# Global attention, window attention and gated convolution over two images

A Trainium2 kernel in Tile, and a series of changes to it. Each change is traced through the code, then its result is given.

The kernel projects q, k and v to DRAM tiles, and `pipeline` then walks 1024 slots (b, c, g, m), where `scores` fills PSUM on TensorE, ScalarE takes the exponentials into "e" tiles, and `products` accumulates into the tile in the single "av" slot while VectorE adds the exponentials into "sum" tiles. When a chunk ends, actions are queued in `later` by slot number: `denominators`, the reciprocal of `inv`, a DRAM round trip through `inv_s` into `rd`, the multiply of `f`, and the append of a `stage` generator. `run_stages` steps the front generator on every fourth slot; a stage does the fusion projection and window attention and stores its rows into `x_s`. In the last chunk `convolve` starts loading rows and weights, and it does the convolutions and the final gating after the slot loop. Under `tc.manual_schedule()` each engine keeps the order of the code, and Tile adds the semaphore waits for tracked accesses and pool slots.

## The inputs

The reference program's inputs, by name, type and shape:

~~~text
x: float32 [2, 256, 64, 64]
L0_conv_mask: float32 [2, 1, 32, 32]
L0_conv_Wq: float32 [256, 256]
L0_conv_bq: float32 [256]
L0_conv_Wk: float32 [256, 256]
L0_conv_bk: float32 [256]
L0_conv_Wv: float32 [256, 256]
L0_conv_bv: float32 [256]
L0_conv_Wf: float32 [256, 512]
L0_conv_bf: float32 [256]
L1_conv_qkv_w: float32 [256, 768]
L1_conv_qkv_b: float32 [768]
L1_conv_out_w: float32 [256, 256]
L1_conv_out_b: float32 [256]
L1_conv_ca_w1: float32 [256, 64]
L1_conv_ca_b1: float32 [64]
L1_conv_ca_w2: float32 [64, 256]
L1_conv_ca_b2: float32 [256]
L1_conv_sa_w1: float32 [64, 4, 7, 7]
L1_conv_sa_b1: float32 [64]
L1_conv_bn1_g: float32 [64]
L1_conv_bn1_b: float32 [64]
L1_conv_bn1_m: float32 [64]
L1_conv_bn1_v: float32 [64]
L1_conv_sa_w2: float32 [256, 1, 7, 7]
L1_conv_sa_b2: float32 [256]
L1_conv_bn2_g: float32 [256]
L1_conv_bn2_b: float32 [256]
L1_conv_bn2_m: float32 [256]
L1_conv_bn2_v: float32 [256]
~~~

## The kernel

This version passes the check below. Parts that the changes do not touch are left out, as marked.

~~~python
import math
from collections import deque
from contextlib import ExitStack
import concourse.bass as bass
import concourse.tile as tile
from concourse import mybir
from concourse.masks import make_identity
from concourse._compat import with_exitstack
F32 = mybir.dt.float32
I32 = mybir.dt.int32
AF = mybir.ActivationFunctionType
ALU = mybir.AluOpType
AX = mybir.AxisListType
PSUM = bass.MemoryType.PSUM
B, C, H, W = 2, 256, 64, 64
N = H * W
P = 128
KC = C // P
CH = 512
NCHUNK = N // CH
HEADS0, HD0 = 8, 32
NPAIR = HEADS0 // 2
HG = 4
NMB = N // P
PB = 4
NPIECE = NMB // PB
AHEAD = 2
EB = 8
DN = 8
EARLY = 8
HEADS1, HD1 = 4, 64
WS = 8
NW = W // WS
CR = 64
KS, PAD = 7, 3
WP = W + 2 * PAD
RB = 30
BLOCKS = ((0, 0, 24), (17, 24, 40), (34, 40, 64))
HALVES = (slice(0, 64), slice(64, 128))
NG = C // 4
UG = 4
UQ = UG // 4
NU = NG // UG
UW = UG * KS
EPS = 1e-5
ROOM = 4 * len(BLOCKS) * UG * WP
SCALE0 = 1.0 / math.sqrt(HD0)
SAFE = 60.0
@with_exitstack
def conv_seq_kernel(ctx: ExitStack, tc: tile.TileContext, a, out):
    nc = tc.nc
    const = ctx.enter_context(tc.tile_pool(name="const", bufs=1))
    dram = ctx.enter_context(tc.tile_pool(name="dram", bufs=1, space=bass.MemoryType.DRAM))
    psum = ctx.enter_context(ExitStack())
    ps = {}
    def psum_layout(name, pairs, ones):
        psum.close()
        for k, n in (("pair", pairs), ("one", ones)):
            ps[k] = psum.enter_context(
                tc.tile_pool(name=f"ps{name}{k}", bufs=n, space=PSUM)
            )
    def psum2(name):
        return ps["pair"].tile([P, 2, CH], F32, tag="s", name=name)
    def psum1(name):
        return ps["one"].tile([P, CH], F32, tag="h", name=name)
    psum_layout("0", 3, 2)
    ident = const.tile([P, P], F32, name="ident")
    make_identity(nc, ident)
    ones = const.tile([P, P], F32, name="ones")
    nc.gpsimd.memset(ones, 1.0)
    headsum = const.tile([P, 32], F32, name="headsum")
    nc.gpsimd.memset(headsum, 0.0)
    for j in range(HG):
        nc.gpsimd.memset(headsum[32 * j : 32 * j + 32, j : j + 1], 1.0)
    keysum = const.tile([P, HEADS0, 4, HEADS0], F32, name="keysum")
    nc.gpsimd.memset(keysum, 0.0)
    for h in range(HEADS0):
        nc.gpsimd.memset(keysum[:, h, :, h : h + 1], 1.0)
    xo = const.tile([P, KC, WS, WP], F32, name="xo")
    nc.gpsimd.memset(xo, 0.0)
    cbias1 = const.tile([P, NU], F32, name="cbias1")
    q_s = {
        (b, c): dram.tile([P, KC * CH], F32, name=f"qs_{b}_{c}")
        for b in range(B)
        for c in range(NCHUNK)
    }
    inv_s = {
        (b, c): dram.tile([HG, KC, 4, P], F32, name=f"invs_{b}_{c}")
        for b in range(B)
        for c in range(NCHUNK)
    }
    mask_s = dram.tile([B, NCHUNK, CH], F32, name="masks")
    x_s = dram.tile([B, len(BLOCKS), P, NG, WP], F32, name="xs")
    w_s = dram.tile([NU, P, 2 * 32 * UW], F32, name="ws")
    k_s, v_s = (
        {
            (b, g, p): dram.tile([P, PB * P], F32, name=f"{n}s_{b}_{g}_{p}")
# ... lines 98 to 104 left out
    def weight(name, shape, src):
        t = const.tile(shape, F32, name=name)
        pending.append((t, src))
        return t
    wf = weight("WfT", [P, 2 * KC, C], a["WfT"].rearrange("(k p) o -> p k o", p=P))
# ... lines 110 to 117 left out
    cb1 = const.tile([P, 1], F32, name="ca_b1")
    cw2 = const.tile([P, C], F32, name="ca_w2")
    for h in range(2):
        pending.append((cb1[64 * h : 64 * h + 64], a["ca_b1"]))
        pending.append((cw2[64 * h : 64 * h + 64], a["ca_w2"]))
    zero_s = dram.tile([P, 2 * 32 * UW], F32, name="zeros")
    r1_s = dram.tile([32 + 4, NU, UW], F32, name="r1s")
    r2_s = dram.tile([32 + 4, NU, 4, UW // 4], F32, name="r2s")
    def prepare(mk, cwp):
        h2 = H // 2
        m3s, mhs = [], []
        for b in range(B):
            m3 = mk.tile([h2, 3, h2 + 2], F32, tag="m3", name=f"m3_{b}")
# ... lines 131 to 137 left out
            nc.gpsimd.dma_start(m3[h2 - 1 : h2, 2, 1 : h2 + 1], a["mask"][b][h2 - 1 : h2, :])
            m3s.append(m3)
        rows = 32 + 4
        bn1 = cwp.tile([rows, NG, 5], F32, name="bn1")
        nc.gpsimd.dma_start(
            bn1, a["bn1"].rearrange("g s o -> (g s o)").partition_broadcast(rows)
        )
        raw1 = cwp.tile([rows, NG, KS], F32, name="raw1")
# ... lines 146 to 149 left out
        bj = cwp.tile([P, NU, 5], F32, name="bj")
# ... lines 151 to 153 left out
        bn2 = cwp.tile([rows, 2, 16, 10], F32, name="bn2")
# ... lines 155 to 163 left out
        raw2 = cwp.tile([rows, 16, 4, KS], F32, name="raw2")
# ... lines 165 to 170 left out
        m1 = cwp.tile([rows, NG, KS], F32, name="m1")
        nc.gpsimd.memset(m1, 0.0)
        m2 = cwp.tile([rows, NU, 4, UQ, KS], F32, name="m2")
        nc.gpsimd.memset(m2, 0.0)
        zero = cwp.tile([P, 2 * 32 * UW], F32, name="zero")
        nc.gpsimd.memset(zero, 0.0)
        for b in range(B):
            for n, r in ((0, 0), (len(BLOCKS) - 1, 31)):
                for q in range(4):
                    nc.gpsimd.dma_start(
# ... lines 181 to 184 left out
        for b, m3 in enumerate(m3s):
            nc.vector.tensor_copy(m3[:, :, 0:1], m3[:, :, 1:2])
            nc.vector.tensor_copy(m3[:, :, h2 + 1 : h2 + 2], m3[:, :, h2 : h2 + 1])
            mid = mk.tile([h2, h2 + 2], F32, tag="mid", name=f"mid_{b}")
            nc.vector.tensor_scalar_mul(mid, m3[:, 1], 0.75)
            mv = mk.tile([h2, 2, h2 + 2], F32, tag="mv", name=f"mv_{b}")
            mh = mk.tile([h2, 2, h2, 2], F32, tag="mh", name=f"mh_{b}")
            for o in range(2):
                nc.vector.scalar_tensor_tensor(
                    mv[:, o], m3[:, 2 * o], 0.25, mid, ALU.mult, ALU.add
                )
            m75 = mk.tile([h2, 2, h2], F32, tag="m75", name=f"m75_{b}")
            nc.vector.tensor_scalar_mul(m75, mv[:, :, 1 : h2 + 1], 0.75)
            for o in range(2):
                nc.vector.scalar_tensor_tensor(
                    mh[:, :, :, o], mv[:, :, 2 * o : 2 * o + h2], 0.25, m75, ALU.mult, ALU.add
                )
            for c in range(NCHUNK):
                dst = mask_s[b, c].rearrange("(w r o x) -> o r w x", w=NW, r=4, o=2)
                for o in range(2):
                    nc.gpsimd.dma_start(
                        dst[o],
                        mh[4 * c : 4 * c + 4, o].rearrange("p (w x) t -> p w (x t)", w=NW),
                    )
# ... lines 209 to 222 left out
        ):
            g, beta, mean, var, cbias = (t[:, :, i] for i in range(5))
            sc, sh = (cwp.tile(list(g.shape), F32, name=name + i) for i in ("_sc", "_sh"))
# ... lines 226 to 270 left out
        yield
    def spread(row, n):
        f = row.shape[-1]
        return row.rearrange("p u f -> u p f").to_broadcast([NU, n, f])
# ... lines 275 to 303 left out
    nm = const.tile([P, B * NCHUNK], F32, name="nm")
    flag = const.tile([1, 1], I32, name="flag")
    warm = const.tile([1, 1], F32, name="warm")
    with (
        tc.tile_pool(name="mk", bufs=2) as mk,
        tc.tile_pool(name="w0", bufs=1) as w0,
        tc.tile_pool(name="st0", bufs=2) as st0,
        tc.tile_pool(name="x0", bufs=1) as x0,
        tc.tile_pool(name="cw", bufs=1) as cwp,
        tc.manual_schedule(),
    ):
        wqk = []
        for n in ("WqT", "WkT", "WvT"):
            t = w0.tile([P, KC, C], F32, name=n)
# ... lines 318 to 321 left out
        for n in ("bq", "bk"):
            t = w0.tile([P, KC], F32, name=n)
# ... lines 324 to 329 left out
        def load_chunk():
            if len(xs0) == len(chunks):
                return
            b, c = chunks[len(xs0)]
            x = x0.tile([P, KC, CH], F32, name=f"x0_{b}_{c}")
            src = a["x"][b].rearrange("(k p) h w -> p k (h w)", p=P)
            nc.sync.dma_start(x, src[:, :, c * CH : (c + 1) * CH])
            xs0.append(x)
        def norms(i, tops):
            s = psum1(f"nrm_{i}")
            for n in range(2 * KC):
                s_ = s[32 * n : 32 * n + 32, 0 : CH // 4]
                nc.tensor.matmul(s_, headsum, tops[:, n, :], start=True, stop=True)
            nc.vector.tensor_reduce(nm[:, i : i + 1], s[:, 0 : CH // 4], AX.X, ALU.max)
# ... lines 344 to 348 left out
        for i, (b, c) in enumerate(chunks):
            load_chunk()
            x = xs0[i]
            sq = st0.tile([P, 2 * KC, CH], F32, tag="sq", name=f"sq_{b}_{c}")
            tops = st0.tile([P, 2 * KC, CH // 4], F32, tag="top4", name=f"top4_{b}_{c}")
            for n, w in (("q", wq), ("k", wk)):
# ... lines 355 to 367 left out
                t = st0.tile([P, KC, CH], F32, tag=n, name=f"{n}st_{b}_{c}")
                bt = bias["b" + n]
                for g in range(KC):
                    nc.scalar.activation(
                        t[:, g, :], s[:, g, :], AF.Identity, bias=bt[:, g : g + 1]
                    )
                nc.scalar.activation(sq[:, 0:KC] if n == "q" else sq[:, KC:], t, AF.Square)
                if n == "q":
                    nc.sync.dma_start(q_s[b, c], t.rearrange("p g n -> p (g n)"))
                else:
                    for g in range(KC):
                        nc.sync.dma_start(k_s[b, g, c], t[:, g, :])
# ... lines 380 to 389 left out
        top = w0.tile([P, 1], F32, name="top")
        for i, (b, c) in enumerate(chunks):
# ... lines 392 to 402 left out
            v = st0.tile([P, KC, 4, P], F32, tag="v", name=f"vst_{b}_{c}")
# ... lines 404 to 409 left out
            if i == 0:
                norms(len(chunks) - 1, last)
                nc.vector.tensor_reduce(top, nm, AX.X, ALU.max)
            elif i == 1:
                nc.tensor.matmul(row[0:1, 0:P], top, ident, start=True, stop=True)
                qk2 = w0.tile([1, 2], F32, name="qk2")
# ... lines 416 to 418 left out
                prod = w0.tile([1, 1], F32, name="prod")
# ... lines 420 to 436 left out
    psum.close()
    def by_columns(out, weights, x, start, stop):
        for o in range(0, weights.shape[-1], 32):
            nc.tensor.matmul(
                out[o : o + 32], weights[:, o : o + 32], x, start=start, stop=stop
            )
    def pipeline(arm, shifted, pools):
        fp, xpool, gp, wp, avp, ctx_conv = pools
        cpool = ctx_conv.enter_context(tc.tile_pool(name=f"conv{arm}", bufs=1))
        ep = ctx_conv.enter_context(tc.tile_pool(name=f"e{arm}", bufs=EB))
        att = ExitStack()
        kvp = att.enter_context(tc.tile_pool(name=f"kv{arm}", bufs=AHEAD + 1))
        qp = att.enter_context(tc.tile_pool(name=f"q{arm}", bufs=2))
        psum_layout(f"att{arm}", 2, 3)
        slots = [
            (b, c, g, m)
            for b in range(B)
            for c in range(NCHUNK)
            for g in range(KC)
            for m in range(NMB)
        ]
        kts, vts, qts, xts, fts, mts = {}, {}, {}, {}, {}, {}
        es, acc, first, totals = {}, {}, {}, {}
        now = [0]
        later = deque()
        stages = deque()
        def at(delay, action):
            later.append((now[0] + delay, action))
        def load_piece(n):
            if n * PB >= len(slots):
                return
            b, c, g, m = slots[n * PB]
            p = m // PB
            nm_ = f"{arm}_{b}_{c}_{g}_{p}"
            k = kvp.tile([P, PB * P], F32, tag="k", name=f"k{nm_}")
            nc.sync.dma_start(k, k_s[b, g, p])
            v = kvp.tile([P, PB, P], F32, tag="v", name=f"v{nm_}")
            nc.sync.dma_start(v, v_s[b, g, p].rearrange("p (m d) -> p m d", m=PB))
            kts[b, c, g, p], vts[b, c, g, p] = k, v
        def load_q(b, c):
            q = qp.tile([P, KC, CH], F32, tag="q", name=f"q{arm}_{b}_{c}")
            nc.sync.dma_start(q, q_s[b, c].rearrange("p (g n) -> p g n", g=KC))
            qts[b, c] = q
        def load_x(b, c):
            x = xpool.tile([P, KC, CH], F32, tag="x", name=f"x{arm}_{b}_{c}")
            src = a["x"][b].rearrange("(k p) h w -> p k (h w)", p=P)
            nc.sync.dma_start(x, src[:, :, c * CH : (c + 1) * CH])
            xts[b, c] = x
            mc = gp.tile([P, CH], F32, tag="mc", name=f"mc{arm}_{b}_{c}")
            nc.sync.dma_start(mc, mask_s[b, c].partition_broadcast(P))
            mts[b, c] = mc
        def row_max(b, c, g):
            q = qts[b, c]
            mx = gp.tile([P, 4, HG, NCHUNK], F32, tag="mx", name=f"mx{arm}_{b}_{c}_{g}")
            for p in range(NPIECE):
                k = kvp.tile([P, PB * P], F32, tag="k", name=f"kx{arm}_{b}_{c}_{g}_{p}")
# ... lines 493 to 509 left out
            neg = gp.tile([P, 4, HG], F32, tag="neg", name=f"neg{arm}_{b}_{c}_{g}")
            nc.vector.tensor_reduce(neg, mx, AX.X, ALU.max, negate=True)
            rows = gp.tile([P, CH], F32, tag="rows", name=f"rows{arm}_{b}_{c}_{g}")
            for j in range(HG):
                s = psum2(f"sh{arm}_{b}_{c}_{g}_{j}")
                r = slice(32 * j, 32 * j + 1)
                for nb in range(4):
# ... lines 517 to 522 left out
                    )
                nc.vector.tensor_copy(rows[r, :], s[r, 0, :])
            return rows
        shift = [None]
        def scores(i):
            b, c, g, m = slots[i]
            if shifted and m == 0:
                shift[0] = row_max(b, c, g)
            k, q = kts[b, c, g, m // PB], qts[b, c]
            cols = slice((m % PB) * P, (m % PB + 1) * P)
            one, pair = psum1(f"s{arm}_{i}_0"), psum2(f"s{arm}_{i}_1")
            last = psum1(f"s{arm}_{i}_2")
            heads = [one, pair[:, 0, :], pair[:, 1, :], last]
            parts = [(one, 0), (pair, slice(1, 3)), (last, 3)]
            for j in range(HG):
                r = slice(32 * j, 32 * j + 32)
                for o in HALVES:
                    nc.tensor.matmul(
                        heads[j][o], k[r, cols][:, o], q[r, g, :], start=True, stop=not shifted
                    )
            if shifted:
                for j in range(HG):
                    r = slice(32 * j, 32 * j + 1)
                    for o in HALVES:
                        nc.tensor.matmul(
                            heads[j][o], ones[r, o], shift[0][r, :], start=False, stop=True
                        )
            e = es[i] = ep.tile([P, HG, CH], F32, tag="e", name=f"e{arm}_{i}")
            def exp(tile, h):
                nc.scalar.activation(e[:, h, :], tile, AF.Exp, scale=SCALE0)
            for part in parts[:-1]:
                exp(*part)
            return lambda: exp(*parts[-1])
        def products(i):
            b, c, g, m = slots[i]
            chains = 1 if (b, c) == (B - 1, NCHUNK - 1) else 2
            if m == 0:
                acc[0] = avp.tile([P, CH], F32, tag="av", name=f"av{arm}_{i}")
                acc[1] = ep.tile([P, HG, CH], F32, tag="sum", name=f"sum{arm}_{i}", bufs=3)
                totals[b, c, g] = acc[1]
                if chains == 2:
                    room = cpool.tile([P, ROOM], F32, tag="room", name=f"odd{arm}_{i}")
                    acc[2] = room[:, 0 : HG * CH].rearrange("p (h n) -> p h n", h=HG)
            av = acc[0]
            e, v = es[i], vts[b, c, g, m // PB]
            start, stop = m == 0, m == NMB - 1
            for j in range(HG):
                r = slice(32 * j, 32 * j + 32)
                nc.tensor.matmul(av[r, :], v[:, m % PB, r], e[:, j, :], start=start, stop=stop)
            e = es.pop(i)
            if m < chains:
                first[m] = e
            else:
                total = acc[1 + m % chains]
                nc.vector.tensor_add(total, first.pop(m % chains, total), e)
            if stop and chains == 2:
                nc.vector.tensor_add(acc[1], acc[1], acc[2])
            if stop:
                if g == 0:
                    fts[b, c] = fp.tile([P, KC, CH], F32, tag="f", name=f"f{arm}_{b}_{c}")
                f = fts[b, c]
                nc.scalar.copy(f[:, g, :], av)
                if g == 0:
                    return
                both = [totals.pop((b, c, gg)) for gg in range(KC)]
                inv = fp.tile([P, P], F32, tag="inv", name=f"inv{arm}_{i}")
                rd = fp.tile([P, KC, 4, P], F32, tag="rd", name=f"rd{arm}_{i}")
                def denominators():
                    s = psum2(f"dn{arm}_{i}")
                    for h in range(HEADS0):
                        for q in range(4):
                            r = slice(32 * q, 32 * q + 32)
                            nc.tensor.matmul(
                                s[r, 0, 0:P],
                                keysum[:, h].rearrange("p i h -> p (i h)"),
                                both[h // HG][:, h % HG, q * P : (q + 1) * P],
                                start=(h == 0),
                                stop=(h == HEADS0 - 1),
                            )
                    nc.scalar.copy(inv, s[:, 0, 0:P])
                def store_inv(engines):
                    for q in range(4):
                        engines[q % len(engines)].dma_start(
                            inv_s[b, c][:, :, q].rearrange("h g n -> g h n"),
                            inv[32 * q : 32 * q + HEADS0],
                        )
                def spread(engines):
                    for h in range(HG):
                        engines[h % len(engines)].dma_start(
                            rd[32 * h : 32 * h + 32].rearrange("p g q n -> p (g q n)"),
                            inv_s[b, c][h].rearrange("g q n -> (g q n)").partition_broadcast(32),
                        )
                late = EB + 1 if (b, c) == (0, 0) else 0
                at(DN, denominators)
                at(DN + 1, lambda: nc.vector.reciprocal(inv, inv))
                queues = (nc.gpsimd,)
                if (b, c) == (B - 1, NCHUNK - 1):
                    queues = (nc.sync, nc.gpsimd)
                at(DN + 1, lambda: store_inv(queues))
                at(DN + 1, lambda: spread(queues))
                at(DN + 7 + late, lambda: nc.vector.tensor_mul(f, f, rd.rearrange("p g q n -> p g (q n)")))
        def stage(b, c):
            x, f = xts.pop((b, c)), fts.pop((b, c))
            tag = f"{arm}_{b}_{c}"
            mc = mts.pop((b, c))
            s = psum2(f"hy{tag}")
            t = gp.tile([P, KC, CH], F32, tag="t", name=f"t{tag}")
            x1 = gp.tile([P, KC, CH], F32, tag="x1", name=f"x1{tag}")
            xw = [x[:, kc, :].rearrange("p (r w c) -> p w r c", r=WS, w=NW) for kc in range(KC)]
            for half in range(2):
                for oc in range(KC):
                    for kc in range(KC * half, KC * half + KC):
                        by_columns(
                            s[:, oc, :],
                            wf[:, kc, oc * P : (oc + 1) * P],
                            f[:, kc - KC, :] if half else xw[kc],
                            start=(kc == 0),
                            stop=(kc == 2 * KC - 1),
# ... lines 641 to 645 left out
            for oc in range(KC):
# ... lines 647 to 652 left out
                )
            nxt = (b, c + 1) if c + 1 < NCHUNK else (b + 1, 0)
            if nxt[0] < B:
                load_x(*nxt)
# ... lines 657 to 669 left out
            gt = gp.tile([P, half], F32, tag="g", name=f"g{tag}")
# ... lines 671 to 683 left out
            t = gp.tile([P, KC, CH], F32, tag="t", name=f"sg{tag}")
# ... lines 685 to 692 left out
            u = wp.tile([P, KC, CH], F32, tag="u", name=f"u{tag}")
            nc.vector.scalar_tensor_tensor(u, t, 1.0, x1, ALU.add, ALU.mult)
            yield True
            qks, es_, mxs, sums = [], [], [], []
# ... lines 697 to 709 left out
            def project_out(hc, s):
                qk = wp.tile([P, 2, CH], F32, tag=f"qk{hc}", name=f"qk{tag}_{hc}")
                for j in range(2):
                    n = KC * j + hc
                    nc.scalar.activation(
                        qk[:, j, :],
                        s[:, j, :],
                        AF.Identity,
                        bias=bqkv[:, n : n + 1],
                        scale=0.5 * HD1**-0.5 if j == 0 else 0.5,
                    )
                qks.append(qk)
            def window_scores(hc):
                qk = qks[hc]
# ... lines 724 to 737 left out
                e = wp.tile([P, 8, 64], F32, tag=f"ew{hc}", name=f"ew{tag}_{hc}")
# ... lines 739 to 741 left out
                mx = gp.tile([P, 8], F32, tag=f"mxw{hc}", name=f"mxw{tag}_{hc}")
                nc.vector.tensor_reduce(mx, e, AX.X, ALU.max, negate=True)
                es_.append(e)
                mxs.append(mx)
            def window_exp(hc):
                e, mx = es_[hc], mxs[hc]
                rs = gp.tile([P, 8], F32, tag=f"rsw{hc}", name=f"rsw{tag}_{hc}")
                for n in range(8):
                    nc.scalar.activation(
                        e[:, n, :],
                        e[:, n, :],
                        AF.Exp,
                        bias=mx[:, n : n + 1],
                        accum_out=rs[:, n : n + 1],
                    )
                sums.append(rs)
            def normalise(hc):
                e, rs = es_[hc], sums[hc]
                nc.vector.reciprocal(rs, rs)
                nc.vector.tensor_mul(e, e, rs.unsqueeze(2).to_broadcast([P, 8, 64]))
            project_out(0, project(0))
# ... lines 763 to 772 left out
            v = wp.tile([P, 4, C], F32, tag="vw", name=f"vw{tag}")
# ... lines 774 to 805 left out
            pt = wp.tile([P, 2, 2, KC, 2, 64], F32, tag="pt", name=f"pt{tag}")
# ... lines 807 to 824 left out
            for kc in range(KC):
                ot = wp.tile([P, CH], F32, tag=f"ew{kc}", name=f"ot{tag}_{kc}")
                ots.append(ot)
                nc.scalar.activation(
                    ot.rearrange("p (t w q) -> p w t q", t=4, w=2),
# ... lines 830 to 835 left out
            y = gp.tile([P, KC, CH], F32, tag="t", name=f"y{tag}")
# ... lines 837 to 848 left out
            for oc in range(KC):
# ... lines 850 to 853 left out
                )
                for n, (x0, _, _) in enumerate(BLOCKS):
                    r0, r1 = max(WS * c, x0 - 1), min(WS * c + WS, x0 + 31)
                    if r0 >= r1:
                        continue
                    for h in range(2):
                        q = 2 * oc + h
                        p = 32 * q + 1 - x0
                        eng = nc.sync if h == 1 and (b, c) == (B - 1, NCHUNK - 1) else nc.gpsimd
                        eng.dma_start(
                            x_s[b, n, p + r0 : p + r1].rearrange("r g w -> g r w"),
                            xo[64 * h : 64 * h + 64, oc, r0 - WS * c : r1 - WS * c, :],
                        )
        items = [(u, (0,)) for u in range(EARLY)] + [(u, (1,)) for u in range(2, EARLY)]
        items += [(u, (0, 1)) for u in range(EARLY, NU)] + [(1, (1,)), (0, (1,))]
        staged, held = [], deque()
        def convolve():
            nb = len(BLOCKS)
            early, xcs, ycs = [], [], []
            room = cpool.tile([P, ROOM], F32, tag="room", name=f"xe{arm}")
            room = room.rearrange("p (k n g w) -> p k n g w", k=4, n=nb, g=UG)
            for k in range(4):
                early.append(room[:, k])
            for k in range(2):
                t = cpool.tile([P, B * nb, WP], F32, name=f"yc{arm}{k}")
                nc.gpsimd.memset(t, 0.0)
                ycs.append(t)
            xs, ws, ys = {}, {}, {}
            weights = deque([*range(1, NU), 1])
            dst = out.rearrange("b (g i) r w -> b i r g w", i=4)
            def load_w(u):
                if u >= NU:
                    return
                n = 2 * 32 * UW
                if u == 0:
                    t = cpool.tile([P, n], F32, name=f"w{arm}{u}")
                else:
                    t = ep.tile([P, HG, CH], F32, tag="e", name=f"w{arm}{u}")
                    t = t.rearrange("p h n -> p (h n)")[:, 0:n]
                nc.sync.dma_start(t, w_s[u])
                ws[u] = t
            def load_x(k):
                u, images = items[k]
                x = xs[k] = early[k % 4] if k < EARLY else xcs[k % 4]
                for i, b in enumerate(images):
                    nc.sync.dma_start(
                        x[:, nb * i : nb * i + nb].rearrange("p n g w -> p n (g w)"),
                        x_s[b, :, :, UG * u : UG * u + UG, :].rearrange("n p g w -> p n (g w)"),
                    )
            def load_rows(k):
                while len(xs) < min(k + 1, len(items)) and (
                    staged or B - 1 not in items[len(xs)][1]
                ):
                    load_x(len(xs))
            def conv1(k):
                if k >= len(items):
                    return
                u, images = items[k]
                n = nb * len(images)
                w = ws[u][:, 0 : 32 * UW].rearrange("p (m g d) -> p g d m", g=UG, d=KS)
                s = psum1(f"c1{arm}{k}")
                for d in range(KS):
# ... lines 916 to 930 left out
            def conv2(k):
                u, images = items[k]
                n = nb * len(images)
                y = ys.pop(k)
                w = ws[u][:, 32 * UW :].rearrange("p (m d) -> p d m", d=KS)
                tiles = [psum2(f"c2{arm}{k}_{hh}") for hh in range(2)]
                for d in range(KS):
# ... lines 938 to 948 left out
                for m in range(len(images)):
                    z = pool.tile([P, 4, nb * W], F32, tag="z", name=f"z{arm}{k}_{m}", bufs=4)
# ... lines 951 to 957 left out
                    nc.scalar.activation(z, z, AF.Copy, bias=0.25, scale=0.25)
                    zs.append(z.rearrange("p j (n x) -> p j n x", x=W))
                while held:
                    held.popleft()()
                return zs
            def gate(k, zs):
                u, images = items[k]
                for m, b in enumerate(images):
                    z = zs[m]
                    x = xs[k][:, nb * m : nb * m + nb, :, PAD : PAD + W]
                    nc.vector.tensor_mul(z, z, x.rearrange("p n g x -> p g n x"))
                    engines = (nc.gpsimd, nc.sync)
                    if k >= len(items) - 2:
                        engines = (nc.scalar, nc.sync)
                    elif staged and k < EARLY:
                        engines = (nc.gpsimd, nc.scalar)
                    stores = 0
                    for n, (x0, r0, r1) in enumerate(BLOCKS):
                        for i in range(4):
                            p = 32 * i + 1 - x0
                            stores += 1
                            args = (
                                dst[b, i, r0:r1, UG * u : UG * u + UG, :],
                                z[p + r0 : p + r1, :, n, :],
                            )
                            eng = engines[stores % len(engines)]
                            if eng is nc.scalar:
                                held.append(lambda a=args: nc.scalar.dma_start(*a))
                            else:
                                eng.dma_start(*args)
                if k == len(items) - 1:
                    while held:
                        held.popleft()()
            def more():
                if staged and not xcs:
                    for n in range(3):
                        t = ep.tile([P, HG, CH], F32, tag="sum", name=f"xl{arm}{n}", bufs=3)
                        t = t.rearrange("p h n -> p (h n)")[:, 0 : B * nb * UG * WP]
                        xcs.append(t.rearrange("p (n g w) -> p n g w", n=B * nb, g=UG, w=WP))
                    xcs.append(pool.tile([P, B * nb, UG, WP], F32, name=f"xl{arm}3"))
                    load_rows(EARLY + 3)
                return bool(xcs)
            load_rows(3)
            load_w(0)
            pool = yield
            for _ in range(4):
                load_w(weights.popleft())
            conv1(0)
            yield
            for k, (u, images) in enumerate(items):
                while len(xs) <= k + 1 < len(items):
                    if not more():
                        yield
# ... lines 1011 to 1016 left out
                gate(k, z)
                if xcs or k + 4 < EARLY:
                    load_rows(k + 4)
                if weights and (weights[0] <= 1 + EB or k >= EARLY):
                    load_w(weights.popleft())
        def run_later():
            for _ in range(len(later)):
                due, action = later.popleft()
                if due <= now[0]:
                    action()
                else:
                    later.append((due, action))
        def run_stages():
            while stages:
                waits = next(stages[0], stages)
                if waits is not stages:
                    return waits
                stages.popleft()
        banded = bands()
        nc.scalar.activation(warm, ones[0:1, 0:1], AF.Exp)
        load_q(0, 0)
        for n in range(AHEAD):
            load_piece(n)
        load_x(0, 0)
        for i in range(2):
            scores(i)()
        for i, (b, c, g, m) in enumerate(slots):
            now[0] = i
            if (b, c, g, m) == (B - 1, NCHUNK - 1, 0, 12):
                for _ in banded:
                    pass
                conv = convolve()
                next(conv)
            if m % PB == 0:
                load_piece(i // PB + AHEAD)
            if g == KC - 1 and m == 0:
                nxt = (b, c + 1) if c + 1 < NCHUNK else (b + 1, 0)
                if nxt[0] < B:
                    load_q(*nxt)
            rest = scores(i + 2) if i + 2 < len(slots) else None
            products(i)
            if rest:
                rest()
            if g == KC - 1 and m == NMB - 1:
                late = EB + 5 if (b, c) == (0, 0) else 0
                at(DN + 8 + late, lambda b=b, c=c: stages.append(stage(b, c)))
            run_later()
            if i % 5 == 1:
                next(banded, None)
            if i % 4 == 0:
                run_stages()
        psum.close()
        att.close()
        psum_layout(f"conv{arm}", 3, 1)
        conv.send(att.enter_context(tc.tile_pool(name=f"late{arm}", bufs=1)))
        next(conv)
        while later:
            now[0] += 1
            run_later()
            if now[0] in (len(slots) + DN, len(slots) + DN + 1):
                next(conv)
        while stages:
            if run_stages():
                next(conv)
        staged.append(True)
        for _ in conv:
            pass
        psum.close()
        att.close()
    def arm(name, shifted):
        with (
            tc.tile_pool(name=f"f{name}", bufs=1) as fp,
            tc.tile_pool(name=f"x{name}", bufs=1) as xpool,
            tc.tile_pool(name=f"g{name}", bufs=1) as gp,
            tc.tile_pool(name=f"w{name}", bufs=1) as wp,
            tc.tile_pool(name=f"av{name}", bufs=1, space=PSUM) as avp,
            ExitStack() as ctx_conv,
            tc.manual_schedule(),
        ):
            pipeline(name, shifted, (fp, xpool, gp, wp, avp, ctx_conv))
# ... lines 1097 to 1101 left out
def _layout(inputs):
    import numpy as np
    t = {k: np.asarray(v) for k, v in inputs.items()}
    l0 = {k[len("L0_conv_") :]: v for k, v in t.items() if k.startswith("L0_conv_")}
    l1 = {k[len("L1_conv_") :]: v for k, v in t.items() if k.startswith("L1_conv_")}
    def cols(v):
        return v.reshape(-1, P).T
    def pairs(v):
        return v.reshape(NPAIR, 2, HD0).transpose(1, 2, 0)
    def shuffled(v):
        v = v.reshape((CR, 2, 2) + v.shape[1:])
        return np.moveaxis(v, (2, 0, 1), (0, 1, 2)).reshape((P, 2) + v.shape[3:])
# ... lines 1114 to 1140 left out
def kernel(**inputs):
# ... lines 1142 to 1145 left out
    aps = {
        k: nc.dram_tensor(f"in_{k}_dram", v.shape, mybir.dt.from_np(v.dtype), kind="ExternalInput").ap()
        for k, v in arrays.items()
    }
    out = nc.dram_tensor("out_0_dram", (B, C, H, W), F32, kind="ExternalOutput").ap()
# ... lines 1151 to 1155 left out
~~~

## The check

Each version is built for the chip and then run in the instruction-level simulator with its race detector on. The run must end, and the outputs must be finite and agree with the reference within bounds. A version can fail by a data race (a PSUM bank conflict among them), a semaphore race, a deadlock, NaN or inf, wrong values, a read of memory that it has not written, or a refusal by the build. The simulator fills memory that was never written with NaN and refuses most reads of bytes that still belong to an earlier tile. Tile gives a tile its slot at its first write; tiles of one tag take their slots in the order in which the code first writes them, while other ready work may be reordered; a deadlock over slots is found when the kernel is built.

## Change 1, to the kernel above

~~~diff
--- before.py
+++ after.py
@@ -76,6 +76,13 @@
     nc.gpsimd.memset(keysum, 0.0)
     for h in range(HEADS0):
         nc.gpsimd.memset(keysum[:, h, :, h : h + 1], 1.0)
+    foldsum = const.tile([P, 3, 4, HEADS0], F32, name="foldsum")
+    nc.gpsimd.memset(foldsum, 0.0)
+    for h in range(HEADS0):
+        n, rows = (0, 32) if h < HG else (1 + (h - HG) // 2, 64)
+        p = rows * (h % HG if h < HG else h % 2)
+        nc.gpsimd.memset(foldsum[p : p + rows, n, :, h : h + 1], 1.0)
+    foldsum = foldsum.rearrange("p n i h -> p n (i h)")
     xo = const.tile([P, KC, WS, WP], F32, name="xo")
     nc.gpsimd.memset(xo, 0.0)
     cbias1 = const.tile([P, NU], F32, name="cbias1")
@@ -455,7 +462,7 @@
             for g in range(KC)
             for m in range(NMB)
         ]
-        kts, vts, qts, xts, fts, mts = {}, {}, {}, {}, {}, {}
+        kts, vts, qts, xts, fts, mts, folds = {}, {}, {}, {}, {}, {}, {}
         es, acc, first, totals = {}, {}, {}, {}
         now = [0]
         later = deque()
@@ -553,6 +560,20 @@
             for part in parts[:-1]:
                 exp(*part)
             return lambda: exp(*parts[-1])
+        def fold(total, b, c, g):
+            if g == 0:
+                t = cpool.tile([P, 2 * 32 * UW], F32, tag="w0", name=f"fold{arm}_{b}_{c}")
+                folds[b, c] = [t[:, n * CH : (n + 1) * CH] for n in range(3)]
+            rows = 32 * (g + 1)
+            for k in range(P // rows):
+                for h in range(HG):
+                    dst = folds[b, c][0 if g == 0 else 1 + h // 2]
+                    p = rows * (h if g == 0 else h % 2)
+                    nc.gpsimd.dma_start(
+                        dst[p : p + rows],
+                        total[rows * k : rows * k + rows, h, :],
+                        accum_op=ALU.add if k else ALU.bypass,
+                    )
         def products(i):
             b, c, g, m = slots[i]
             chains = 1 if (b, c) == (B - 1, NCHUNK - 1) else 2
@@ -582,22 +603,30 @@
                     fts[b, c] = fp.tile([P, KC, CH], F32, tag="f", name=f"f{arm}_{b}_{c}")
                 f = fts[b, c]
                 nc.scalar.copy(f[:, g, :], av)
+                if chains == 2:
+                    fold(totals.pop((b, c, g)), b, c, g)
                 if g == 0:
                     return
-                both = [totals.pop((b, c, gg)) for gg in range(KC)]
+                both = [] if chains == 2 else [totals.pop((b, c, gg)) for gg in range(KC)]
+                parts = folds.pop((b, c), [])
                 inv = fp.tile([P, P], F32, tag="inv", name=f"inv{arm}_{i}")
                 rd = fp.tile([P, KC, 4, P], F32, tag="rd", name=f"rd{arm}_{i}")
                 def denominators():
                     s = psum2(f"dn{arm}_{i}")
-                    for h in range(HEADS0):
+                    terms = [
+                        (keysum[:, h].rearrange("p i h -> p (i h)"), both[h // HG][:, h % HG, :])
+                        for h in range(HEADS0 if both else 0)
+                    ]
+                    terms += [(foldsum[:, n], part) for n, part in enumerate(parts)]
+                    for n, (weights, x) in enumerate(terms):
                         for q in range(4):
                             r = slice(32 * q, 32 * q + 32)
                             nc.tensor.matmul(
                                 s[r, 0, 0:P],
-                                keysum[:, h].rearrange("p i h -> p (i h)"),
-                                both[h // HG][:, h % HG, q * P : (q + 1) * P],
-                                start=(h == 0),
-                                stop=(h == HEADS0 - 1),
+                                weights,
+                                x[:, q * P : (q + 1) * P],
+                                start=(n == 0),
+                                stop=(n == len(terms) - 1),
                             )
                     nc.scalar.copy(inv, s[:, 0, 0:P])
                 def store_inv(engines):
@@ -613,14 +642,15 @@
                             inv_s[b, c][h].rearrange("g q n -> (g q n)").partition_broadcast(32),
                         )
                 late = EB + 1 if (b, c) == (0, 0) else 0
-                at(DN, denominators)
-                at(DN + 1, lambda: nc.vector.reciprocal(inv, inv))
+                wait = DN + 2 * (chains == 2)
+                at(wait, denominators)
+                at(wait + 1, lambda: nc.vector.reciprocal(inv, inv))
                 queues = (nc.gpsimd,)
                 if (b, c) == (B - 1, NCHUNK - 1):
                     queues = (nc.sync, nc.gpsimd)
-                at(DN + 1, lambda: store_inv(queues))
-                at(DN + 1, lambda: spread(queues))
-                at(DN + 7 + late, lambda: nc.vector.tensor_mul(f, f, rd.rearrange("p g q n -> p g (q n)")))
+                at(wait + 1, lambda: store_inv(queues))
+                at(wait + 1, lambda: spread(queues))
+                at(wait + 7 + late, lambda: nc.vector.tensor_mul(f, f, rd.rearrange("p g q n -> p g (q n)")))
         def stage(b, c):
             x, f = xts.pop((b, c)), fts.pop((b, c))
             tag = f"{arm}_{b}_{c}"
@@ -886,7 +916,7 @@
                     return
                 n = 2 * 32 * UW
                 if u == 0:
-                    t = cpool.tile([P, n], F32, name=f"w{arm}{u}")
+                    t = cpool.tile([P, n], F32, tag="w0", name=f"w{arm}{u}")
                 else:
                     t = ep.tile([P, HG, CH], F32, tag="e", name=f"w{arm}{u}")
                     t = t.rearrange("p h n -> p (h n)")[:, 0:n]
@@ -1042,7 +1072,7 @@
             scores(i)()
         for i, (b, c, g, m) in enumerate(slots):
             now[0] = i
-            if (b, c, g, m) == (B - 1, NCHUNK - 1, 0, 12):
+            if (b, c, g, m) == (B - 1, NCHUNK - 1, 0, 16):
                 for _ in banded:
                     pass
                 conv = convolve()
@@ -1059,7 +1089,7 @@
                 rest()
             if g == KC - 1 and m == NMB - 1:
                 late = EB + 5 if (b, c) == (0, 0) else 0
-                at(DN + 8 + late, lambda b=b, c=c: stages.append(stage(b, c)))
+                at(DN + 8 + ((b, c) != (B - 1, NCHUNK - 1)) + late, lambda b=b, c=c: stages.append(stage(b, c)))
             run_later()
             if i % 5 == 1:
                 next(banded, None)
~~~

The change folds the totals of two-chain chunks with accumulating DMAs into a "w0" tile, sums them through `foldsum`, and delays the denominators, the stages and the convolution's start. Two things are to be checked: whether each `stage` reads its `f` before `products` writes the next tile of tag "f", and whether every fold tile is read by `denominators` before its "w0" slot is refilled.

`fp` and `avp` have `bufs=1`, so "f" and "av" own one slot each. Chunk (0, 0) ends at i = 63 with `late` = `EB + 5` = 13, so its stage is appended 8 + 8 + 1 + 13 slots later, at i = 93. In the slot loop `run_stages` runs only when `i % 4 == 0`, so the stage first steps at the end of i = 96. Before that, `products(95)` (g = 0, m = 31) traces `nc.scalar.copy(f[:, g, :], av)` into the next `f`.

That copy waits for the "f" slot, which the stage's matmuls must still read. They stand on TensorE behind `products(96)`, whose first matmul needs the "av" slot. The tile made at i = 64 holds that slot until the copy has read it. Under `tc.manual_schedule()` TensorE keeps the order of the code, so the circle closes.

Fold tiles are in order: `denominators` reads at i = 73 and the next fold writes at 95. The last is read at slot 9 of the last chunk, ahead of `load_w(0)` at 16. The "f" circle alone deadlocks the build.

Verdict: it deadlocks.

Result: the version deadlocked.

~~~text
DeadlockException: Deadlock detected!
Tile fa_0_1_3382 (needed by I-3383, InstTensorCopy from kernel.py::605) is waiting for a slot of tag 'f' of pool 'fa' (bufs=1); all of that tag's slots are held by fa_0_0_1965.
Tile xa_0_1_3472 (needed by I-3473, InstDMACopy from kernel.py::490) is waiting for a slot of tag 'x' of pool 'xa' (bufs=1); all of that tag's slots are held by xa_0_0_1252.
Tile ava_96_3422 (needed by I-3425, InstMatmult from kernel.py::592) is waiting for a slot of tag 'av' of pool 'ava' (bufs=1); all of that tag's slots are held by ava_64_2697.
If the tiles on a line above must be live at the same time, raise bufs= for their tag or give some of them another tag.
  line 1181, in kernel: with tile.TileContext(nc) as tc:
~~~

## Change 2, to the kernel above

~~~diff
--- before.py
+++ after.py
@@ -1042,7 +1042,7 @@
             scores(i)()
         for i, (b, c, g, m) in enumerate(slots):
             now[0] = i
-            if (b, c, g, m) == (B - 1, NCHUNK - 1, 0, 12):
+            if (b, c, g, m) == (B - 1, NCHUNK - 1, 0, 16):
                 for _ in banded:
                     pass
                 conv = convolve()
~~~

The change creates `convolve` and runs its first step at m equal to 16 of the last chunk's first group instead of 12. Two things are to be checked: whether the `room` slot taken for `early` has no reader left from an `odd` tile by then, and whether `w_s` and image 0's rows of `x_s` are written before `load_w(0)` and `load_rows(3)` read them.

`cpool` has `bufs=1`, so "room" is one slot. An `odd` tile is made at m = 0 only when `chains == 2`, and chunk (1, 7) has one chain, so the last `odd` tile belongs to chunk (1, 6), g = 1. Its last reader is `nc.vector.tensor_add(acc[1], acc[1], acc[2])` at m = 31, 17 slots before slot 16 of the last chunk. The row loads into `early` are traced after that add and wait for its release. No later tile asks for the slot.

The loop `for _ in banded:` stands in the same branch ahead of `conv = convolve()`, so whatever that generator still has to issue precedes `load_w(0)`. `load_rows(3)` covers items 0 to 3, all of image 0.

The diff moves both reads four slots down the code and moves no write of `x_s`, so each write traced ahead of slot 12 is also ahead of slot 16. `stage(1, 6)` first steps at the end of slot 16, after the reads, and stores to image 1 only. Tracked accesses to the DRAM tiles turn this order into waits.

Verdict: it passes the check.

Result: the version passed the check.

## Change 3, on top of change 2

~~~diff
--- before.py
+++ after.py
@@ -76,6 +76,13 @@
     nc.gpsimd.memset(keysum, 0.0)
     for h in range(HEADS0):
         nc.gpsimd.memset(keysum[:, h, :, h : h + 1], 1.0)
+    foldsum = const.tile([P, 3, 4, HEADS0], F32, name="foldsum")
+    nc.gpsimd.memset(foldsum, 0.0)
+    for h in range(HEADS0):
+        n, rows = (0, 32) if h < HG else (1 + (h - HG) // 2, 64)
+        p = rows * (h % HG if h < HG else h % 2)
+        nc.gpsimd.memset(foldsum[p : p + rows, n, :, h : h + 1], 1.0)
+    foldsum = foldsum.rearrange("p n i h -> p n (i h)")
     xo = const.tile([P, KC, WS, WP], F32, name="xo")
     nc.gpsimd.memset(xo, 0.0)
     cbias1 = const.tile([P, NU], F32, name="cbias1")
@@ -455,7 +462,7 @@
             for g in range(KC)
             for m in range(NMB)
         ]
-        kts, vts, qts, xts, fts, mts = {}, {}, {}, {}, {}, {}
+        kts, vts, qts, xts, fts, mts, folds = {}, {}, {}, {}, {}, {}, {}
         es, acc, first, totals = {}, {}, {}, {}
         now = [0]
         later = deque()
@@ -553,6 +560,20 @@
             for part in parts[:-1]:
                 exp(*part)
             return lambda: exp(*parts[-1])
+        def fold(total, b, c, g):
+            if g == 0:
+                t = cpool.tile([P, 2 * 32 * UW], F32, tag="w0", name=f"fold{arm}_{b}_{c}")
+                folds[b, c] = [t[:, n * CH : (n + 1) * CH] for n in range(3)]
+            rows = 32 * (g + 1)
+            for k in range(P // rows):
+                for h in range(HG):
+                    dst = folds[b, c][0 if g == 0 else 1 + h // 2]
+                    p = rows * (h if g == 0 else h % 2)
+                    nc.gpsimd.dma_start(
+                        dst[p : p + rows],
+                        total[rows * k : rows * k + rows, h, :],
+                        accum_op=ALU.add if k else ALU.bypass,
+                    )
         def products(i):
             b, c, g, m = slots[i]
             chains = 1 if (b, c) == (B - 1, NCHUNK - 1) else 2
@@ -582,22 +603,30 @@
                     fts[b, c] = fp.tile([P, KC, CH], F32, tag="f", name=f"f{arm}_{b}_{c}")
                 f = fts[b, c]
                 nc.scalar.copy(f[:, g, :], av)
+                if chains == 2:
+                    fold(totals.pop((b, c, g)), b, c, g)
                 if g == 0:
                     return
-                both = [totals.pop((b, c, gg)) for gg in range(KC)]
+                both = [] if chains == 2 else [totals.pop((b, c, gg)) for gg in range(KC)]
+                parts = folds.pop((b, c), [])
                 inv = fp.tile([P, P], F32, tag="inv", name=f"inv{arm}_{i}")
                 rd = fp.tile([P, KC, 4, P], F32, tag="rd", name=f"rd{arm}_{i}")
                 def denominators():
                     s = psum2(f"dn{arm}_{i}")
-                    for h in range(HEADS0):
+                    terms = [
+                        (keysum[:, h].rearrange("p i h -> p (i h)"), both[h // HG][:, h % HG, :])
+                        for h in range(HEADS0 if both else 0)
+                    ]
+                    terms += [(foldsum[:, n], part) for n, part in enumerate(parts)]
+                    for n, (weights, x) in enumerate(terms):
                         for q in range(4):
                             r = slice(32 * q, 32 * q + 32)
                             nc.tensor.matmul(
                                 s[r, 0, 0:P],
-                                keysum[:, h].rearrange("p i h -> p (i h)"),
-                                both[h // HG][:, h % HG, q * P : (q + 1) * P],
-                                start=(h == 0),
-                                stop=(h == HEADS0 - 1),
+                                weights,
+                                x[:, q * P : (q + 1) * P],
+                                start=(n == 0),
+                                stop=(n == len(terms) - 1),
                             )
                     nc.scalar.copy(inv, s[:, 0, 0:P])
                 def store_inv(engines):
@@ -613,8 +642,9 @@
                             inv_s[b, c][h].rearrange("g q n -> (g q n)").partition_broadcast(32),
                         )
                 late = EB + 1 if (b, c) == (0, 0) else 0
-                at(DN, denominators)
-                at(DN + 1, lambda: nc.vector.reciprocal(inv, inv))
+                wait = DN + 2 * (chains == 2)
+                at(wait, denominators)
+                at(wait + 1, lambda: nc.vector.reciprocal(inv, inv))
                 queues = (nc.gpsimd,)
                 if (b, c) == (B - 1, NCHUNK - 1):
                     queues = (nc.sync, nc.gpsimd)
@@ -886,7 +916,7 @@
                     return
                 n = 2 * 32 * UW
                 if u == 0:
-                    t = cpool.tile([P, n], F32, name=f"w{arm}{u}")
+                    t = cpool.tile([P, n], F32, tag="w0", name=f"w{arm}{u}")
                 else:
                     t = ep.tile([P, HG, CH], F32, tag="e", name=f"w{arm}{u}")
                     t = t.rearrange("p h n -> p (h n)")[:, 0:n]
@@ -1058,8 +1088,8 @@
             if rest:
                 rest()
             if g == KC - 1 and m == NMB - 1:
-                late = EB + 5 if (b, c) == (0, 0) else 0
-                at(DN + 8 + late, lambda b=b, c=c: stages.append(stage(b, c)))
+                late = EB + 4 if (b, c) == (0, 0) else 0
+                at(DN + 8 + ((b, c) != (B - 1, NCHUNK - 1)) + late, lambda b=b, c=c: stages.append(stage(b, c)))
             run_later()
             if i % 5 == 1:
                 next(banded, None)
~~~

The change folds two-chain totals by accumulating DMAs into a "w0" tile, sums them through `foldsum`, and moves the denominators, the reciprocal and the stages to new delays. Two things are to be checked: whether `store_inv` and `spread` run only after `inv` holds its reciprocals, and whether each `stage` reads its `f` before the next tile of tag "f" is written.

Chunk (0, 0) ends at i = 63 with two chains, so `wait` is 10. `denominators` is due at i = 73 and the reciprocal at 74, but `at(DN + 1, lambda: store_inv(queues))` and the `spread` line still add 9 and fall due at 72. The first write of `inv` is `nc.scalar.copy(inv, s[:, 0, 0:P])` inside `denominators`. At i = 72 `store_inv` therefore traces four DMAs that read `inv[32 * q : 32 * q + HEADS0]` from a tile nobody has written. A tracked dependency cannot point to a write that comes later in the code.

The stage of (0, 0) is due at 63 + 17 + 12 = 92, a multiple of four, and steps in that iteration, before `products(95)` writes the next `f`. Other two-chain chunks reach theirs at slot 80 against 95. This place holds.

The unwritten `inv` is met first in chunk (0, 0) and recurs in every two-chain chunk. `fp` opens after the pools of the first `with` block have closed, so the bytes that are read can still be an earlier tile's, and the simulator refuses such a read; a chip would carry the stale bytes through `inv_s` and `rd` into `f`.

Verdict: it reads memory that it has not written, or goes out of bounds.

Result: the version read memory that it had not written, or went out of bounds.

~~~text
RuntimeError: Attempt to read data for sbuf tensor inva_63_2676 (id: 267) accessed memory that's potentially conflicting with
  - WqT_235 (line 324, id: 27)
~~~

## Change 4, to the kernel above

This one passes the check and is taken as given; a later change starts from it.

~~~diff
--- before.py
+++ after.py
@@ -76,6 +76,13 @@
     nc.gpsimd.memset(keysum, 0.0)
     for h in range(HEADS0):
         nc.gpsimd.memset(keysum[:, h, :, h : h + 1], 1.0)
+    foldsum = const.tile([P, 3, 4, HEADS0], F32, name="foldsum")
+    nc.gpsimd.memset(foldsum, 0.0)
+    for h in range(HEADS0):
+        n, rows = (0, 32) if h < HG else (1 + (h - HG) // 2, 64)
+        p = rows * (h % HG if h < HG else h % 2)
+        nc.gpsimd.memset(foldsum[p : p + rows, n, :, h : h + 1], 1.0)
+    foldsum = foldsum.rearrange("p n i h -> p n (i h)")
     xo = const.tile([P, KC, WS, WP], F32, name="xo")
     nc.gpsimd.memset(xo, 0.0)
     cbias1 = const.tile([P, NU], F32, name="cbias1")
@@ -455,7 +462,7 @@
             for g in range(KC)
             for m in range(NMB)
         ]
-        kts, vts, qts, xts, fts, mts = {}, {}, {}, {}, {}, {}
+        kts, vts, qts, xts, fts, mts, folds = {}, {}, {}, {}, {}, {}, {}
         es, acc, first, totals = {}, {}, {}, {}
         now = [0]
         later = deque()
@@ -553,6 +560,20 @@
             for part in parts[:-1]:
                 exp(*part)
             return lambda: exp(*parts[-1])
+        def fold(total, b, c, g):
+            if g == 0:
+                t = cpool.tile([P, 2 * 32 * UW], F32, tag="w0", name=f"fold{arm}_{b}_{c}")
+                folds[b, c] = [t[:, n * CH : (n + 1) * CH] for n in range(3)]
+            rows = 32 * (g + 1)
+            for k in range(P // rows):
+                for h in range(HG):
+                    dst = folds[b, c][0 if g == 0 else 1 + h // 2]
+                    p = rows * (h if g == 0 else h % 2)
+                    nc.gpsimd.dma_start(
+                        dst[p : p + rows],
+                        total[rows * k : rows * k + rows, h, :],
+                        accum_op=ALU.add if k else ALU.bypass,
+                    )
         def products(i):
             b, c, g, m = slots[i]
             chains = 1 if (b, c) == (B - 1, NCHUNK - 1) else 2
@@ -886,7 +907,7 @@
                     return
                 n = 2 * 32 * UW
                 if u == 0:
-                    t = cpool.tile([P, n], F32, name=f"w{arm}{u}")
+                    t = cpool.tile([P, n], F32, tag="w0", name=f"w{arm}{u}")
                 else:
                     t = ep.tile([P, HG, CH], F32, tag="e", name=f"w{arm}{u}")
                     t = t.rearrange("p h n -> p (h n)")[:, 0:n]
~~~

## Change 5, on top of change 4

~~~diff
--- before.py
+++ after.py
@@ -603,22 +603,30 @@
                     fts[b, c] = fp.tile([P, KC, CH], F32, tag="f", name=f"f{arm}_{b}_{c}")
                 f = fts[b, c]
                 nc.scalar.copy(f[:, g, :], av)
+                if chains == 2:
+                    fold(totals.pop((b, c, g)), b, c, g)
                 if g == 0:
                     return
-                both = [totals.pop((b, c, gg)) for gg in range(KC)]
+                both = [] if chains == 2 else [totals.pop((b, c, gg)) for gg in range(KC)]
+                parts = folds.pop((b, c), [])
                 inv = fp.tile([P, P], F32, tag="inv", name=f"inv{arm}_{i}")
                 rd = fp.tile([P, KC, 4, P], F32, tag="rd", name=f"rd{arm}_{i}")
                 def denominators():
                     s = psum2(f"dn{arm}_{i}")
-                    for h in range(HEADS0):
+                    terms = [
+                        (keysum[:, h].rearrange("p i h -> p (i h)"), both[h // HG][:, h % HG, :])
+                        for h in range(HEADS0 if both else 0)
+                    ]
+                    terms += [(foldsum[:, n], part) for n, part in enumerate(parts)]
+                    for n, (weights, x) in enumerate(terms):
                         for q in range(4):
                             r = slice(32 * q, 32 * q + 32)
                             nc.tensor.matmul(
                                 s[r, 0, 0:P],
-                                keysum[:, h].rearrange("p i h -> p (i h)"),
-                                both[h // HG][:, h % HG, q * P : (q + 1) * P],
-                                start=(h == 0),
-                                stop=(h == HEADS0 - 1),
+                                weights,
+                                x[:, q * P : (q + 1) * P],
+                                start=(n == 0),
+                                stop=(n == len(terms) - 1),
                             )
                     nc.scalar.copy(inv, s[:, 0, 0:P])
                 def store_inv(engines):
@@ -634,14 +642,15 @@
                             inv_s[b, c][h].rearrange("g q n -> (g q n)").partition_broadcast(32),
                         )
                 late = EB + 1 if (b, c) == (0, 0) else 0
-                at(DN, denominators)
-                at(DN + 1, lambda: nc.vector.reciprocal(inv, inv))
+                wait = DN + 2 * (chains == 2)
+                at(wait, denominators)
+                at(wait + 1, lambda: nc.vector.reciprocal(inv, inv))
                 queues = (nc.gpsimd,)
                 if (b, c) == (B - 1, NCHUNK - 1):
                     queues = (nc.sync, nc.gpsimd)
-                at(DN + 1, lambda: store_inv(queues))
-                at(DN + 1, lambda: spread(queues))
-                at(DN + 7 + late, lambda: nc.vector.tensor_mul(f, f, rd.rearrange("p g q n -> p g (q n)")))
+                at(wait + 1, lambda: store_inv(queues))
+                at(wait + 1, lambda: spread(queues))
+                at(wait + 7 + late, lambda: nc.vector.tensor_mul(f, f, rd.rearrange("p g q n -> p g (q n)")))
         def stage(b, c):
             x, f = xts.pop((b, c)), fts.pop((b, c))
             tag = f"{arm}_{b}_{c}"
@@ -1063,7 +1072,7 @@
             scores(i)()
         for i, (b, c, g, m) in enumerate(slots):
             now[0] = i
-            if (b, c, g, m) == (B - 1, NCHUNK - 1, 0, 12):
+            if (b, c, g, m) == (B - 1, NCHUNK - 1, 0, 16):
                 for _ in banded:
                     pass
                 conv = convolve()
@@ -1079,8 +1088,8 @@
             if rest:
                 rest()
             if g == KC - 1 and m == NMB - 1:
-                late = EB + 5 if (b, c) == (0, 0) else 0
-                at(DN + 8 + late, lambda b=b, c=c: stages.append(stage(b, c)))
+                late = EB + 4 if (b, c) == (0, 0) else 0
+                at(DN + 8 + ((b, c) != (B - 1, NCHUNK - 1)) + late, lambda b=b, c=c: stages.append(stage(b, c)))
             run_later()
             if i % 5 == 1:
                 next(banded, None)
~~~

The change calls `fold` for two-chain chunks, sums its result through `foldsum` in `denominators`, and shifts the normalisation, the stages and the convolution's start. Two things are to be checked: whether the accumulating DMAs into each fold tile are ordered and complete before `denominators` reads it, and whether each `stage` reads its normalised `f` before `products` writes the next tile of tag "f".

`fold` issues 16 DMAs for g = 0, four on each 32-row block, and 8 for g = 1, two on each 64-row block. The first on a block uses `ALU.bypass`, the rest `ALU.add`. Nothing holds the bytes between an accumulate's read and its write (the Trainium skill, "DMA: Bandwidth & Descriptors"), so each needs the previous one's completion; overlapping writes to one tracked tile receive that wait. `denominators`, 10 slots after the chunk's end, reads the three filled views and waits for all 24. It runs at slot 73 from the chunk's start, before the next fold writes "w0" at 95. The last fold is read at slot 9 of the last chunk, before `load_w(0)` at 16.

For (0, 0) the multiply is due at 63 + 10 + 7 + 9 = 89 and the stage at 63 + 17 + 12 = 92. As 92 is a multiple of four, it steps there, as in the kernel above, before `products(95)` writes the next `f`. Other two-chain chunks have both due at slot 80; `later` keeps the multiply first, and `run_later` precedes `run_stages`. The last chunk uses 15 and 16.

Verdict: it passes the check.

Result: the version passed the check.

## Change 6, on top of change 5

~~~diff
--- before.py
+++ after.py
@@ -1072,7 +1072,7 @@
             scores(i)()
         for i, (b, c, g, m) in enumerate(slots):
             now[0] = i
-            if (b, c, g, m) == (B - 1, NCHUNK - 1, 0, 16):
+            if (b, c, g, m) == (B - 1, NCHUNK - 1, 0, 12):
                 for _ in banded:
                     pass
                 conv = convolve()
@@ -1088,8 +1088,8 @@
             if rest:
                 rest()
             if g == KC - 1 and m == NMB - 1:
-                late = EB + 4 if (b, c) == (0, 0) else 0
-                at(DN + 8 + ((b, c) != (B - 1, NCHUNK - 1)) + late, lambda b=b, c=c: stages.append(stage(b, c)))
+                late = EB + 5 if (b, c) == (0, 0) else 0
+                at(DN + 8 + late, lambda b=b, c=c: stages.append(stage(b, c)))
             run_later()
             if i % 5 == 1:
                 next(banded, None)
~~~

The change moves the convolution's first step back to m equal to 12 and restores the earlier delays for appending stages, while the folded denominators keep theirs. Two things are to be checked: whether each `f` is multiplied by `rd` before its `stage` reads it, and whether the last fold tile is read by `denominators` before `load_w(0)` takes the "w0" slot.

For a two-chain chunk other than (0, 0), `wait` is 10, so the multiply of `f` is due 17 slots after the end, at slot 80 from the chunk's start. The append is due after `DN + 8` = 16, at slot 79, one slot earlier. Appending only queues a generator, and 79 is not a multiple of four. At slot 80 `run_later()` traces the multiply, and only then does `run_stages()` step the stage; the next `f` is written at 95. Chunk (0, 0) multiplies at 63 + 17 + 9 = 89 and appends at 63 + 16 + 13 = 92, which steps at once, ahead of 95. The one-chain last chunk multiplies after 15 slots and appends after 16. Every stage reads a normalised `f`.

The last two-chain chunk is (1, 6), so it makes the last fold tile. Its `denominators` is due 10 slots after its end, at slot 9 of chunk (1, 7). `load_w(0)` is traced at the top of slot 12 and waits for those matmuls before its DMA fills the one "w0" slot. Chunk (1, 7) never calls `fold`, so nothing takes the slot back.

Verdict: it passes the check.

Result: the version passed the check.

## Change 7, to the kernel above

~~~diff
--- before.py
+++ after.py
@@ -613,8 +613,9 @@
                             inv_s[b, c][h].rearrange("g q n -> (g q n)").partition_broadcast(32),
                         )
                 late = EB + 1 if (b, c) == (0, 0) else 0
-                at(DN, denominators)
-                at(DN + 1, lambda: nc.vector.reciprocal(inv, inv))
+                wait = DN + 2 * (chains == 2)
+                at(wait, denominators)
+                at(wait + 1, lambda: nc.vector.reciprocal(inv, inv))
                 queues = (nc.gpsimd,)
                 if (b, c) == (B - 1, NCHUNK - 1):
                     queues = (nc.sync, nc.gpsimd)
~~~

The change schedules `denominators` and the reciprocal two slots later for chunks with two chains and leaves the other delayed actions where they were. Two things are to be checked: whether `store_inv` and `spread` are issued after the reciprocal has written `inv`, and whether the `sum` tiles held for the later `denominators` are released before their three slots are needed again.

Chunk (0, 0) ends at i = 63 with `chains` equal to 2, so `wait` is 10. That puts `denominators` at i = 73 and the reciprocal at 74. `store_inv` and `spread` keep `DN + 1`, so `run_later` issues them at i = 72. The only lines that write `inv` are the `nc.scalar.copy(inv, s[:, 0, 0:P])` at 73 and the reciprocal at 74. The four DMAs of `store_inv` thus read `inv[32 * q : 32 * q + HEADS0]` ahead of every write in the code, and no tracked dependency can order them behind one.

The "sum" tag has three slots. Chunk (0, 0) holds two until `denominators` reads them at 73. The next chunk's g = 0 tile is first written at its m = 2, i = 66, in the third slot, and its g = 1 tile at i = 98, after the release. That place holds.

What breaks is `inv` of chunk (0, 0): it has no slot of its own when it is read, and as `fp` opens after the pools of the first `with` block have closed, the bytes there can still belong to an earlier tile, a read that the simulator refuses. A chip would pass the stale bytes through `inv_s` and `rd` into `f`.

Verdict: it reads memory that it has not written, or goes out of bounds.

Result: the version read memory that it had not written, or went out of bounds.

~~~text
RuntimeError: Attempt to read data for sbuf tensor inva_63_2641 (id: 265) accessed memory that's potentially conflicting with
  - WqT_225 (line 317, id: 26)
~~~
